# A change to a kernel

A Trainium2 kernel in raw Bass. Each change is traced through the code before it is run; then its result is given, and at the end why.

## The inputs

From the reference program:

~~~python
kernel_name = 'mk_xattn_ffn_d2_seqx_r4_553c8e'
~~~

The reference program's inputs, by name, type and shape:

~~~text
x: float32 [4, 512, 512]
ctx_2048: float32 [4, 512, 512]
mask_Bx1xS2_ff0: float32 [4, 1, 512]
L0_ffn_gate_w: float32 [64, 512]
L0_ffn_w_gate: float32 [64, 512, 352]
L0_ffn_w_up: float32 [64, 512, 352]
L0_ffn_w_down: float32 [64, 352, 512]
L0_ffn_sw_gate: float32 [512, 704]
L0_ffn_sw_up: float32 [512, 704]
L0_ffn_sw_down: float32 [704, 512]
L1_xattn_Wh: float32 [4, 128, 128]
L1_xattn_wg_w: float32 [512, 512]
L1_xattn_wo_w: float32 [512, 512]
L1_xattn_gn_gamma: float32 [512]
L1_xattn_gn_beta: float32 [512]
L1_ffn_router_w: float32 [16, 512]
L1_ffn_e_bias: float32 [16]
L1_ffn_gate_up_proj: float32 [16, 384, 512]
L1_ffn_down_proj: float32 [16, 512, 192]
L1_ffn_shared_gate_w: float32 [192, 512]
L1_ffn_shared_up_w: float32 [192, 512]
L1_ffn_shared_down_w: float32 [512, 192]
~~~

## The kernel

This version passes the check below. Parts that the changes do not touch are left out, as marked.

~~~python
import numpy as np
import concourse.bass as bass
from concourse import mybir
from contextlib import ExitStack
F32 = mybir.dt.float32
BF16 = mybir.dt.bfloat16
I32 = mybir.dt.int32
U32 = mybir.dt.uint32
ALU = mybir.AluOpType
ACT = mybir.ActivationFunctionType
AX = mybir.AxisListType
P = 128
B = 4
S = 512
D = 512
T = B * S
NT = T // P
KC = D // P
TB = S // P
LN_EPS = 1e-5
# ... lines 21 to 25 left out
E0, K0, I0, CAP = 64, 6, 352, 64
E1, K1, I1 = 16, 4, 192
IS0, IS1 = 2 * I0, I1
NH, HD = 4, 128
N_TILES0 = E0 * CAP // P
N_TILES1 = T * K1 // P + E1
# ... lines 32 to 38 stand in the diff
def chunks(width):
    return [(c, min(P, width - c)) for c in range(0, width, P)]
class Chain:
    def __init__(self, eng, sem):
        self.eng, self.sem, self.n = eng, sem, 0
    def __call__(self, ins):
        ins.then_inc(self.sem, 1)
        self.n += 1
        self.eng.wait_ge(self.sem, self.n)
class Program:
    def __init__(self, nc, dram, ctx):
        self.nc, self.dram, self.ctx, self.sems = nc, dram, ctx, []
        self.bank = [ctx.enter_context(nc.psum_tensor(f"bank{i}", [P, 512], F32)) for i in range(8)]
        self.x = self.sb(ctx, "x_res", [P, NT, D])
        self.xnT = None
        self.const = self.sb(ctx, "const", [P, C_ALL])
        self.up = self.sb(ctx, "up", [P, P], BF16)
        self.ones = self.sb(ctx, "ones", [P, P], BF16)
        self.tile_expert = self.sb(ctx, "tile_expert", [P, N_TILES1], I32)
        self.ident = self.const[:, C_ID:C_ID + P]
    def sb(self, ctx, name, shape, dt=F32):
        return ctx.enter_context(self.nc.sbuf_tensor(name, shape, dt))
    def hold_xnT(self, ctx, name):
        self.xnT = self.sb(ctx, name, [P, KC, T])
    def sem(self, name):
        self.sems.append(self.nc.alloc_semaphore(name=name))
        return self.sems[-1]
# ... lines 66 to 69 left out
def rsqrt_steps(nc, link, out, var, sd, tmp):
    link(nc.vector.reciprocal(out, sd))
    link(nc.vector.tensor_tensor(tmp, out, out, ALU.mult))
    link(nc.vector.tensor_tensor(tmp, tmp, var, ALU.mult))
    link(nc.vector.tensor_scalar(tmp, tmp, -0.5, 1.5, ALU.mult, ALU.add))
    link(nc.vector.tensor_tensor(out, out, tmp, ALU.mult))
def cross_attention(pg):
    nc, x, bank = pg.nc, pg.x, pg.bank
    with ExitStack() as ctx:
        def sb(name, shape, dt=F32):
            return pg.sb(ctx, "xa_" + name, shape, dt)
        c = sb("context", [P, NT, S])
        xh = sb("normed", [P, NT, D])
        mask = sb("mask", [P, B, S])
# ... lines 84 to 89 left out
        stats = sb("stats", [P, NT, 6])
        mv = sb("mv", [P, NT, 2])
        var = sb("var", [P, NT])
        sd = sb("sd", [P, NT])
        rs = sb("rs", [P, NT])
        tmp = sb("tmp", [P, NT])
# ... lines 96 to 106 left out
        var_ready = pg.sem("xa_var_ready")
        sd_ready = pg.sem("xa_sd_ready")
        normed = pg.sem("xa_normed")
# ... lines 110 to 113 left out
        turned = pg.sem("xa_turned")
        copied = pg.sem("xa_copied")
# ... lines 116 to 123 left out
        with nc.Block() as block:
# ... lines 125 to 234 left out
            def _(pe):
                def turn(n):
# ... lines 237 to 243 left out
                    last.then_inc(turned, 1)
                def multiply(n):
                    pe.wait_ge(copied, n + 1)
# ... lines 247 to 252 left out
                for n in range(NT):
                    if n % TB == 0 and n:
                        multiply(n - 1)
                    turn(n)
# ... lines 257 to 263 stand in the diff
        stats = pg.sb(ctx, name + "_stats", [P, NT, 6])
        mv = pg.sb(ctx, name + "_mv", [P, NT, 2])
        var = pg.sb(ctx, name + "_var", [P, NT])
        sd = pg.sb(ctx, name + "_sd", [P, NT])
        rs = pg.sb(ctx, name + "_rs", [P, NT])
        tmp = pg.sb(ctx, name + "_tmp", [P, NT])
        dve = pg.sem(name + "_dve")
        var_ready = pg.sem(name + "_var_ready")
        sd_ready = pg.sem(name + "_sd_ready")
        normed = pg.sem(name + "_normed")
# ... lines 274 to 280 stand in the diff
                link = Chain(v, dve)
                for n in range(NT):
                    last = nc.vector.bn_stats(stats[:, n, :], x[:, n, :])
                link(last)
                for n in range(NT):
                    last = nc.vector.bn_aggr(mv[:, n, :], stats[:, n, :])
                link(last)
                link(nc.vector.tensor_scalar(var[:], mv[:, :, 1], LN_EPS, None, ALU.add))
                nc.vector.tensor_copy(tmp[:], var[:]).then_inc(var_ready, 1)
                v.wait_ge(sd_ready, 1)
                rsqrt_steps(nc, link, rs[:], var[:], sd[:], tmp[:])
                for n in range(NT):
                    if n >= 4:
                        v.wait_ge(turned, n - 3)
# ... lines 295 to 299 left out
            def _(act):
                act.wait_ge(var_ready, 1)
                nc.scalar.activation(sd[:], var[:], ACT.Sqrt).then_inc(sd_ready, 1)
                for n in range(NT):
                    act.wait_ge(turned, n + 1)
                    nc.scalar.copy(pg.xnT[:, :, n * P:(n + 1) * P],
                                   bank[n % 4][:].rearrange("p (k t) -> p k t", k=KC)).then_inc(copied, 1)
            @block.tensor
            def _(pe):
                for n in range(NT):
                    pe.wait_ge(normed, n + 1)
                    if n >= 4:
                        pe.wait_ge(copied, n - 3)
                    for k in range(KC):
                        last = nc.tensor.transpose(bank[n % 4][:, k * P:(k + 1) * P], xh[:, n % 4, k * P:(k + 1) * P],
                                                   pg.ident)
                    last.then_inc(turned, 1)
            if rows is not None:
                @block.sync
                def _(sp):
# ... lines 320 to 334 stand in the diff
    parts = chunks(W)
    NP = len(parts)
    name = f"r{layer}_"
    groups = T // 512
    slot_list = dram[f"list{layer}"]
    n_slots = (N_TILES0 if first else N_TILES1) * P
    with ExitStack() as ctx:
        def sb(n, shape, dt=F32):
            return pg.sb(ctx, name + n, shape, dt)
        router = sb("router", [P, KC, E])
        if not first:
            gate_up = sb("gate_up", [P, KC, 2 * W])
            down = sb("down", [P, NP, D])
            silu = sb("silu", [P, 2, 512])
            hT = sb("hT", [P, NP, 512])
        bias = sb("bias", [P, E])
        logits = sb("logits", [P, NT, E])
        value = sb("value", [P, NT, E])
        top = sb("top", [P, NT, 8])
        top_at = sb("top_at", [P, NT, 8], U32)
        at = sb("at", [P, NT, 8])
        chosen = sb("chosen", [P, NT, K, E], BF16)
        work = sb("work", [P, 4, K, E])
        mask = sb("mask", [P, NT, E], BF16)
        before = sb("before", [P, NT + 1, E], BF16)
        pos = sb("pos", [P, NT, E])
        slot = sb("slot", [P, NT, K])
        kept = sb("kept", [P, NT, K])
        total = sb("total", [P, NT])
# ... lines 364 to 366 left out
        after = sb("after", [P, N_TILES1, E]) if not first else None
        tok = sb("tok", [P, NT, 1], I32)
        slots = sb("slots", [P, NT, K], I32)
# ... lines 370 to 372 left out
        router_in = pg.sem(name + "router_in")
# ... lines 374 to 378 left out
        logits_copied = pg.sem(name + "logits_copied")
        sig_ready = pg.sem(name + "sig_ready")
        shifted = pg.sem(name + "shifted")
        exp_ready = pg.sem(name + "exp_ready")
        masks_ready = pg.sem(name + "masks_ready")
        pos_ready = pg.sem(name + "pos_ready")
        slots_ready = pg.sem(name + "slots_ready")
        gated = pg.sem(name + "gated")
        silued = pg.sem(name + "silued")
        multiplied = pg.sem(name + "multiplied")
        downed = pg.sem(name + "downed")
        summed = pg.sem(name + "summed")
        now_ready = pg.sem(name + "now_ready")
        waited = pg.sem(name + "waited")
        x_stored = pg.sem(name + "x_stored")
        scattered = [pg.sem(f"{name}scattered{i}") for i in range(2)]
        with nc.Block() as block:
# ... lines 396 to 619 left out
            def _(pool):
# ... lines 621 to 639 left out
                pool.wait_ge(scattered[0], 16 * K * NT // 2)
                pool.wait_ge(scattered[1], 16 * K * NT // 2)
class Experts0:
    def __init__(self, pg, ctx):
        self.nc, self.dram = pg.nc, pg.dram
        self.full, self.rest = I0 // P, I0 % P
        self.gate_up = pg.sb(ctx, "e0_gate_up", [P, 2, 2, KC, 2 * I0])
        self.down = pg.sb(ctx, "e0_down", [P, 2, 2, self.full, D])
        self.down_rest = pg.sb(ctx, "e0_down_rest", [self.rest, 2, 2, D])
        self.gu_in = [[pg.sem(f"e0_gu_in{i}_{e}") for e in range(2)] for i in range(2)]
        self.down_in = [pg.sem(f"e0_down_in{i}") for i in range(2)]
    def load_gate_up(self, sp, j, i, e):
        sp.dma_start(self.gate_up[:, i, e], self.dram["gate_up0"][j, :, e]).then_inc(self.gu_in[i][e], 16)
# ... lines 653 to 670 stand in the diff
        entries = sb("entries", [P, N, 2], I32)
        second = sb("second", [M, N, 2], I32)
        ids = [sb(f"ids{i}", [P, 1], I32) for i in range(2)]
        targets = [sb(f"targets{i}", [M, 2], I32) for i in range(2)]
        rows = [sb(f"rows{i}", [P, D]) for i in range(2)]
        xT = sb("xT", [P, KC, P])
        silu = sb("silu", [P, W])
# ... lines 678 to 688 stand in the diff
        rows_in = [pg.sem(f"e0_rows_in{i}") for i in range(2)]
        cleared = pg.sem("e0_cleared")
        added = [pg.sem(f"e0_added{e}") for e in range(2)]
# ... lines 692 to 694 left out
        gated = pg.sem("e0_gated")
        silued = pg.sem("e0_silued")
        h_ready = pg.sem("e0_h_ready")
        h_turned = pg.sem("e0_h_turned")
        hT_ready = pg.sem("e0_hT_ready")
# ... lines 700 to 712 stand in the diff
                def load_gate_up(j, i):
                    sp.wait_ge(gated, j - 1)
                    sp.wait_ge(gu_in[1 - i][1], (j - 2 + i) * 8 + 16)
                    weights.load_gate_up(sp, j, i, 0)
                    sp.wait_ge(down_in[i], (j - 2 - i) * 16 + 32)
                    weights.load_gate_up(sp, j, i, 1)
                def load_down(j, i):
                    sp.wait_ge(downed, j - 1)
                    if not (isinstance(j, int) and j == N - 1):
                        sp.wait_ge(gu_in[1 - i][0], (j + i) * 8 + 16)
                    weights.load_down(sp, j, i)
# ... lines 724 to 751 stand in the diff
                def gather(j, i):
                    if not (isinstance(j, int) and j < 2):
                        pool.wait_ge(rows_in[i], (j - i) * 8)
                    nc.gpsimd.tensor_copy(ids[i][:], entries[:, j, 0:1]).then_inc(ids_ready, 1)
# ... lines 756 to 758 left out
                    pool.sem_inc(waited, 1)
                    nc.gpsimd.indirect_dma_start(
                        out=rows[i][:], out_offset=None, in_=dram["rows"],
                        in_offset=bass.IndirectOffsetOnAxis(ap=ids[i][:, 0:1], axis=0),
                        bounds_check=T - 1, oob_is_err=False).then_inc(rows_in[i], 16)
# ... lines 764 to 800 left out
            def _(pe):
# ... lines 802 to 806 left out
                def gate(j, i):
# ... lines 808 to 818 left out
                    last.then_inc(gated, 1)
# ... lines 820 to 824 left out
                def go_down(j, i):
# ... lines 826 to 828 left out
                    for c, (o, w) in enumerate(parts):
                        for e in range(2):
                            r = slice(e * M, (e + 1) * M)
                            rhs = down[:, i, e, c, :] if c < full else down_rest[:, i, e, :]
# ... lines 833 to 881 stand in the diff
                    act.wait_ge(row_turned, j + 1)
                    nc.scalar.copy(xT[:], bank[2][:].rearrange("p (k t) -> p k t", k=KC)).then_inc(xT_ready, 1)
# ... lines 884 to 894 stand in the diff
                    nc.scalar.activation(y[i][:], bank[4][:], ACT.Copy,
                                         scale=entries[:, j, 1:2].bitcast(F32)).then_inc(y_ready, 1)
                def unit(u, last_unit=False):
# ... lines 898 to 916 stand in the diff
                    v.wait_ge(silued, j + 1)
                    nc.vector.tensor_tensor(h[:], silu[:], bank[1][:, 0:W], ALU.mult).then_inc(h_ready, 1)
                def copy_hT(j):
                    v.wait_ge(h_turned, j + 1)
# ... lines 921 to 952 stand in the diff
    piece = W // 2
    parts = [(0, piece), (piece, piece)]
    NP = len(parts)
    name = "e1_"
    with ExitStack() as ctx:
        def sb(n, shape, dt=F32):
            return pg.sb(ctx, name + n, shape, dt)
        gate_up = sb("gate_up", [P, 2, KC, 2 * W])
        down = sb("down", [piece, 2, NP, D])
        entries = sb("entries", [P, n_tiles, 2], I32)
        ids = [sb(f"ids{i}", [P, 1], I32) for i in range(2)]
        targets = [sb(f"targets{i}", [P, 1], I32) for i in range(2)]
        rows = [sb(f"rows{i}", [P, D]) for i in range(2)]
        xT = sb("xT", [P, 2, KC, P])
        silu = sb("silu", [P, 2, W])
        h = sb("h", [P, 2, W])
        hT = sb("hT", [P, NP, P])
# ... lines 970 to 981 left out
        gated = pg.sem(name + "gated")
        silued = pg.sem(name + "silued")
# ... lines 984 to 986 left out
        downed = pg.sem(name + "downed")
        y_ready = pg.sem(name + "y_ready")
        waited = pg.sem(name + "waited")
# ... lines 990 to 1006 left out
                def load_down(j, i, again):
                    w = expert(j)
                    if again:
                        sp.wait_ge(downed, done(j) - 2)
                        hold()
                    sp.dma_start(down[:, i], dram["down1"][w]).then_inc(down_in[i], 16)
# ... lines 1013 to 1177 left out
        summed = pg.sem("routed_summed")
        with nc.Block() as block:
            @block.sync
            def _(sp):
                for b in range(B):
                    for e in range(2):
                        sp.dma_start(y[e][:, TB * b:TB * b + TB, :], pg.dram[f"total0_{e}"][b * S:(b + 1) * S, :].rearrange(
                            "(n p) d -> p n d", p=P)).then_inc(fetched[b], 16)
            @block.vector
            def _(v):
                for b in range(B):
                    four = slice(TB * b, TB * b + TB)
                    v.wait_ge(fetched[b], 32)
                    nc.vector.tensor_tensor(x[:, four, :], x[:, four, :], y[0][:, four, :], ALU.add).then_inc(summed, 1)
                    v.wait_ge(summed, b + 1)
                    nc.vector.tensor_tensor(x[:, four, :], x[:, four, :], y[1][:, four, :], ALU.add)
def retention(pg):
    nc, x, xnT, bank, dram = pg.nc, pg.x, pg.xnT, pg.bank, pg.dram
# ... lines 1196 to 1202 left out
    nc, xnT, bank, dram = pg.nc, pg.xnT, pg.bank, pg.dram
    def sb(n, shape, dt=F32):
        return pg.sb(ctx, "rt_" + n, shape, dt)
# ... lines 1206 to 1224 left out
        def _(sp):
            def load(h, i, again):
                if again:
                    sp.wait_ge(projected, (h - 1) * 12)
                    sp.wait_ge(weighed, (h - 1) * TB)
                sp.dma_start(wh[i][:], dram["wh"][h]).then_inc(head_in[i], 16)
                sp.dma_start(cT[i][:], dram["contextT"][h]).then_inc(head_in[i], 16)
                sp.dma_start(decay[i][:], dram["decay"][h]).then_inc(head_in[i], 16)
            load(0, 0, False)
            load(1, 1, False)
            for h in range(2, NH):
                load(h, h % 2, True)
        @block.gpsimd
        def _(pool):
            nc.gpsimd.memset(aT[:], 1.0).then_inc(ones_ready, 1)
# ... lines 1240 to 1309 left out
    nc, x, xnT, bank, dram = pg.nc, pg.x, pg.xnT, pg.bank, pg.dram
    def sb(n, shape, dt=F32):
        return pg.sb(ctx, "ro_" + n, shape, dt)
# ... lines 1313 to 1318 left out
    stats = sb("stats", [P, NT, 6])
    mv = sb("mv", [P, NT, 2])
    var = sb("var", [P, NT])
    sd = sb("sd", [P, NT])
    rs = sb("rs", [P, NT])
    tmp = sb("tmp", [P, NT])
    wg_in, wo_in, gb_in = pg.sem("ro_wg_in"), pg.sem("ro_wo_in"), pg.sem("ro_gb_in")
    dve = pg.sem("ro_dve")
    var_ready, sd_ready = pg.sem("ro_var_ready"), pg.sem("ro_sd_ready")
    centred = pg.sem("ro_centred")
    scaled = pg.sem("ro_scaled")
    normed = pg.sem("ro_normed")
    gated = pg.sem("ro_gated")
    wy_ready = pg.sem("ro_wy_ready")
    turned = pg.sem("ro_turned")
    copied = pg.sem("ro_copied")
# ... lines 1335 to 1338 left out
        def _(sp):
            sp.dma_start(wg[:], dram["wg"]).then_inc(wg_in, 16)
            sp.dma_start(gamma[:], dram["gamma"]).then_inc(gb_in, 16)
            sp.dma_start(beta[:], dram["beta"]).then_inc(gb_in, 16)
            sp.dma_start(wo[:], dram["wo"]).then_inc(wo_in, 16)
        @block.gpsimd
        def _(pool):
            pool.wait_ge(gb_in, 32)
            for n in range(NT):
                pool.wait_ge(centred, n + 1)
                nc.gpsimd.tensor_tensor(o[:, n, :], o[:, n, :], gamma[:], ALU.mult).then_inc(scaled, 1)
                pool.wait_ge(scaled, n + 1)
                nc.gpsimd.tensor_tensor(o[:, n, :], o[:, n, :], beta[:], ALU.add).then_inc(normed, 1)
# ... lines 1352 to 1423 left out
def copy_rows(pg, rows, out):
    nc = pg.nc
    done = pg.sem("out_done")
    with nc.Block() as block:
        @block.sync
        def _(sp):
            for b in range(B):
                sp.dma_start(out[b * S:(b + 1) * S, :], rows[b * S:(b + 1) * S, :]).then_inc(done, 16)
            sp.wait_ge(done, 16 * B)
def store_x(pg, out):
    nc = pg.nc
    done = pg.sem("out_done")
    with nc.Block() as block:
        @block.sync
        def _(sp):
            for n in range(NT):
                sp.dma_start(out[n * P:(n + 1) * P, :], pg.x[:, n, :]).then_inc(done, 16)
            sp.wait_ge(done, 16 * NT)
STAGES = 4
def build(nc, dram, out):
    with ExitStack() as ctx:
        pg = Program(nc, dram, ctx)
# ... lines 1446 to 1457 stand in the diff
            with ExitStack() as scope:
                pg.hold_xnT(scope, "xnT1")
                layernorm(pg, "ln1")
# ... lines 1461 to 1467 stand in the diff
        else:
            store_x(pg, out)
def decay_table():
    gamma = (1.0 - 2.0 ** (-5.0 - np.arange(NH, dtype=np.float32))).astype(np.float32)
    at = np.arange(S, dtype=np.float32)
    expo = at[None, :] - at[:, None]
# ... lines 1474 to 1487 left out
def kernel(**inputs):
# ... lines 1489 to 1522 left out
    dram, sent = {}, {}
    for name, v in arrays.items():
        v = np.ascontiguousarray(v)
        sent[f"in_{name}"] = v
        dram[name] = nc.dram_tensor(f"in_{name}", v.shape, mybir.dt.from_np(v.dtype), kind="ExternalInput").ap()
    dram["rows"] = nc.dram_tensor("rows", (T, D), F32).ap()
    dram["turned_rows"] = nc.dram_tensor("turned_rows", (UNITS, P, KC, UNIT), F32).ap()
    for layer, tiles in ((0, N_TILES0), (1, N_TILES1)):
        dram[f"list{layer}"] = nc.dram_tensor(f"list{layer}", (tiles * P, 2), I32).ap()
    for e in range(2):
        dram[f"total0_{e}"] = nc.dram_tensor(f"total0_{e}", (T + P, D), F32).ap()
    dram["total1"] = nc.dram_tensor("total1", (T + P, D), F32).ap()
# ... lines 1535 to 1538 left out
~~~

## The check

Each version is built for the chip and then run in the instruction-level simulator with its race detector on. The run must end, and the outputs must be finite and agree with the reference within bounds. A version can fail by a data race, a semaphore race, a deadlock, NaN or inf, wrong values, a read of memory that it has not written, or a refusal by the build. The simulator fills memory that was never written with NaN and refuses most reads of bytes that still belong to an earlier tile. The race detector takes semaphore waits and drains, with what follows from them, as order. Queue order serves between TensorE's matmuls and transposes, except in the row-tile case below; on another engine it does not order a compute instruction's write after an earlier compute instruction's read, whatever the distance. It also counts as data races, when nothing orders them, two engines on one PSUM bank and 32-partition quadrant, reads included; two matmuls from different row tiles of one tiling mode into one bank and quadrant; and two Pool instructions in which different Q7 cores both read or both write the same 16 partitions, the cores being counted from each operand's start partition. A wait on an engine's compute instruction covers its earlier compute instructions. Most reads of SBUF or PSUM bytes last written under another tensor's name are refused, padding included.

## Change 1, to the kernel above

~~~diff
--- before.py
+++ after.py
@@ -32,7 +32,8 @@
 AHEAD = 2
 UNIT = 2 * P
 UNITS = T // UNIT
-STEP = N_TILES0 // UNITS
+UNITS0 = UNITS // 2
+STEP = N_TILES0 // (UNITS - UNITS0)
 SKIPPED = 1 << 20
 C_ID, C_UP, C_IOTA, C_TOK, C_START = 0, 128, 256, 320, 336
 C_ALL = C_START + N_TILES1
@@ -257,7 +258,7 @@
                     if n % TB:
                         multiply(n - 1)
                 multiply(NT - 1)
-def layernorm(pg, name, rows=None, turned_rows=None):
+def layernorm(pg, name, rows=None):
     nc, x, bank = pg.nc, pg.x, pg.bank
     with ExitStack() as ctx:
         xh = pg.sb(ctx, name + "_normed", [P, 4, D])
@@ -274,7 +275,6 @@
         turned = pg.sem(name + "_turned")
         copied = pg.sem(name + "_copied")
         stored = [pg.sem(f"{name}_stored{i}") for i in range(4)]
-        unit_stored = pg.sem(name + "_unit_stored")
         with nc.Block() as block:
             @block.vector
             def _(v):
@@ -320,15 +320,341 @@
                     for n in range(NT):
                         sp.wait_ge(normed, n + 1)
                         sp.dma_start(rows[n * P:(n + 1) * P, :], xh[:, n % 4, :]).then_inc(stored[n % 4], 16)
-                        if turned_rows is not None and n % 2:
-                            sp.wait_ge(copied, n + 1)
-                            sp.dma_start(turned_rows[n // 2],
-                                         pg.xnT[:, :, (n - 1) * P:(n + 1) * P]).then_inc(unit_stored, 16)
                     for i in range(4):
                         sp.wait_ge(stored[i], 16 * (NT // 4))
-                    if turned_rows is not None:
-                        sp.wait_ge(unit_stored, 16 * (NT // 2))
-def route(pg, layer, out=None, preload=None):
+class Shared0:
+    def __init__(self, pg, ctx):
+        self.pg, self.nc, self.parts = pg, pg.nc, chunks(IS0)
+        self.n = len(self.parts)
+        self.gate_up = pg.sb(ctx, "s0_gate_up", [P, KC, 2 * IS0])
+        self.down = pg.sb(ctx, "s0_down", [P, self.n, D])
+        self.silu = pg.sb(ctx, "s0_silu", [P, 2, UNIT])
+        self.hT = pg.sb(ctx, "s0_hT", [P, self.n, UNIT])
+        self.weights_in = pg.sem("s0_weights_in")
+        self.gated = pg.sem("s0_gated")
+        self.silued = pg.sem("s0_silued")
+        self.multiplied = pg.sem("s0_multiplied")
+        self.downed = pg.sem("s0_downed")
+        self.summed = pg.sem("s0_summed")
+        self.waited = pg.sem("s0_waited")
+    def load(self, sp):
+        sp.dma_start(self.gate_up[:], self.pg.dram["shared_gate_up0"]).then_inc(self.weights_in, 16)
+        for c, (o, w) in enumerate(self.parts):
+            sp.dma_start(self.down[0:w, c, :], self.pg.dram["shared_down0"][o:o + w, :]).then_inc(self.weights_in, 16)
+    def tensor(self, pe, u, piece, xT, xT_in, arrived):
+        nc, bank, n = self.nc, self.pg.bank, self.n
+        if piece < n:
+            c, (o, w) = piece, self.parts[piece]
+            if c == 0:
+                pe.wait_ge(xT_in, arrived)
+            elif c == 1:
+                pe.wait_ge(self.summed, 2 * u + 1)
+            else:
+                pe.wait_ge(self.multiplied, u * n + c - 1)
+            if w < P:
+                pe.sem_inc(self.waited, 1)
+            for half in range(2):
+                for k in range(KC):
+                    last = nc.tensor.matmul(bank[5 + c % 2][0:w, half * UNIT:(half + 1) * UNIT],
+                                            self.gate_up[:, k, half * IS0 + o:half * IS0 + o + w], xT[:, k, :],
+                                            start=(k == 0), stop=(k == KC - 1))
+            last.then_inc(self.gated, 1)
+        else:
+            t = piece - n
+            if t == 0:
+                pe.wait_ge(self.multiplied, u * n + n)
+            for c, (o, w) in enumerate(self.parts):
+                last = nc.tensor.matmul(bank[7 - t][:], self.hT[0:w, c, t * P:(t + 1) * P], self.down[0:w, c, :],
+                                        start=(c == 0), stop=(c == n - 1))
+            last.then_inc(self.downed, 1)
+    def scalar(self, act, u, piece):
+        if piece < self.n:
+            w = self.parts[piece][1]
+            act.wait_ge(self.gated, u * self.n + piece + 1)
+            self.nc.scalar.activation(self.silu[0:w, piece % 2, :], self.pg.bank[5 + piece % 2][0:w, 0:UNIT],
+                                      ACT.Silu).then_inc(self.silued, 1)
+    def vector(self, v, u, piece):
+        nc, bank, x = self.nc, self.pg.bank, self.pg.x
+        if piece < self.n:
+            w = self.parts[piece][1]
+            v.wait_ge(self.silued, u * self.n + piece + 1)
+            if piece == 0:
+                v.wait_ge(self.downed, 2 * u + 1)
+            nc.vector.tensor_tensor(self.hT[0:w, piece, :], self.silu[0:w, piece % 2, :],
+                                    bank[5 + piece % 2][0:w, UNIT:2 * UNIT], ALU.mult).then_inc(self.multiplied, 1)
+        else:
+            t = piece - self.n
+            v.wait_ge(self.downed, 2 * u + t + 2)
+            nc.vector.tensor_tensor(x[:, 2 * u + t, :], x[:, 2 * u + t, :], bank[7 - t][:],
+                                    ALU.add).then_inc(self.summed, 1)
+def route0(pg, experts, shared):
+    nc, x, bank, dram = pg.nc, pg.x, pg.bank, pg.dram
+    E, K = E0, K0
+    KEPT = UNITS0 * UNIT // P
+    with ExitStack() as ctx:
+        def sb(n, shape, dt=F32):
+            return pg.sb(ctx, "r0_" + n, shape, dt)
+        xnT = sb("xnT", [P, KC, (KEPT + TB) * P])
+        xh = sb("normed", [P, TB, D])
+        router = sb("router", [P, KC, E])
+        stats = sb("stats", [P, TB, 6])
+        mv = sb("mv", [P, NT, 2])
+        var = sb("var", [P, NT])
+        sd = sb("sd", [P, NT])
+        rs = sb("rs", [P, NT])
+        tmp = sb("tmp", [P, NT])
+        logits = sb("logits", [P, 2, TB, E])
+        value = sb("value", [P, TB, E])
+        top = sb("top", [P, TB, 8])
+        top_at = sb("top_at", [P, TB, 8], U32)
+        top_i = sb("top_i", [P, TB, K], I32)
+        at = sb("at", [P, TB, 8])
+        high = sb("high", [P, TB, K])
+        chosen = sb("chosen", [P, TB, K, E], BF16)
+        work = sb("work", [P, TB, K, E], BF16)
+        count = sb("count", [P, TB, E])
+        mask = sb("mask", [P, TB, E], BF16)
+        before = sb("before", [P, TB + 1, E], BF16)
+        place = sb("place", [P, TB, E], BF16)
+        slot = sb("slot", [P, TB, K])
+        kept = sb("kept", [P, TB, K])
+        total = sb("total", [P, TB])
+        slots = sb("slots", [P, NT, K], I32)
+        entries = sb("entries", [P, NT, K, 2], I32)
+        router_in = pg.sem("r0_router_in")
+        dve = pg.sem("r0_dve")
+        var_ready, sd_ready = pg.sem("r0_var_ready"), pg.sem("r0_sd_ready")
+        normed = pg.sem("r0_normed")
+        row_stored = [pg.sem(f"r0_row_stored{i}") for i in range(TB)]
+        unit_stored = [pg.sem(f"r0_unit_stored{i}") for i in range(TB // 2)]
+        turned, copied = pg.sem("r0_turned"), pg.sem("r0_copied")
+        routed = pg.sem("r0_routed")
+        logits_copied = pg.sem("r0_logits_copied")
+        masks_ready = pg.sem("r0_masks_ready")
+        placed = pg.sem("r0_placed")
+        shifted, exp_ready = pg.sem("r0_shifted"), pg.sem("r0_exp_ready")
+        slots_ready = pg.sem("r0_slots_ready")
+        scattered = pg.sem("r0_scattered")
+        def column(n):
+            return n * P if n < KEPT else (KEPT + n % TB) * P
+        def half(b):
+            return slice(b % 2 * TB * E, (b % 2 + 1) * TB * E)
+        with nc.Block() as block:
+            @block.sync
+            def _(sp):
+                sp.dma_start(router[:], dram["router0"]).then_inc(router_in, 16)
+                shared.load(sp)
+                for b in range(B):
+                    for n in range(TB * b, TB * b + TB):
+                        sp.wait_ge(normed, n + 1)
+                        sp.dma_start(dram["rows"][n * P:(n + 1) * P, :], xh[:, n % TB, :]).then_inc(row_stored[n % TB], 16)
+                    for n in range(TB * b, TB * b + TB, 2):
+                        if n >= KEPT:
+                            sp.wait_ge(copied, n + 2)
+                            sp.dma_start(dram["turned_rows"][n // 2], xnT[:, :, column(n):column(n) + UNIT]
+                                         ).then_inc(unit_stored[n % TB // 2], 16)
+                    if b < 2:
+                        experts.preload(sp, b)
+                for i in range(TB):
+                    sp.wait_ge(row_stored[i], 16 * B)
+                    if i % 2 == 0:
+                        sp.wait_ge(unit_stored[i // 2], 16 * (NT - KEPT) // TB)
+            @block.gpsimd
+            def _(pool):
+                for n in range(NT):
+                    if n % TB == 0:
+                        pool.wait_ge(slots_ready, n // TB + 1)
+                    for k in range(K):
+                        nc.gpsimd.indirect_dma_start(
+                            out=dram["list0"], out_offset=bass.IndirectOffsetOnAxis(ap=slots[:, n, k:k + 1], axis=0),
+                            in_=entries[:, n, k, :], in_offset=None, bounds_check=N_TILES0 * P - 1,
+                            oob_is_err=False).then_inc(scattered, 16)
+                pool.wait_ge(scattered, 16 * K * NT)
+            @block.tensor
+            def _(pe):
+                def turn(n):
+                    pe.wait_ge(normed, n + 1)
+                    if n >= 2:
+                        pe.wait_ge(copied, n - 1)
+                    for k in range(KC):
+                        last = nc.tensor.transpose(bank[n % 2][:, k * P:(k + 1) * P], xh[:, n % TB, k * P:(k + 1) * P],
+                                                   pg.ident)
+                    last.then_inc(turned, 1)
+                def choose(n):
+                    pe.wait_ge(copied, n + 1)
+                    at = half(n // TB).start + n % TB * E
+                    for k in range(KC):
+                        last = nc.tensor.matmul(bank[2][:, at:at + E], xnT[:, k, column(n):column(n) + P],
+                                                router[:, k, :], start=(k == 0), stop=(k == KC - 1))
+                    if n % TB == TB - 1:
+                        last.then_inc(routed, 1)
+                def turn_batch(b):
+                    if b >= 2:
+                        pe.wait_ge(logits_copied, b - 1)
+                    turn(TB * b)
+                    for n in range(TB * b + 1, TB * b + TB):
+                        turn(n)
+                        choose(n - 1)
+                    choose(TB * b + TB - 1)
+                def place_batch(b):
+                    pe.wait_ge(masks_ready, b + 1)
+                    nc.tensor.matmul(bank[3][:, half(b)], pg.up[:], mask[:], start=True, stop=False)
+                    nc.tensor.matmul(bank[3][:, half(b)], pg.ones[:], before[:, 0:TB, :], start=False,
+                                     stop=True).then_inc(placed, 1)
+                pe.wait_ge(router_in, 16)
+                turn_batch(0)
+                pe.wait_ge(shared.weights_in, 16 * (shared.n + 1))
+                for b in range(B):
+                    for piece in range(STEP):
+                        shared.tensor(pe, b, piece, xnT[:, :, b * UNIT:(b + 1) * UNIT], copied, 2 * b + 2)
+                        if piece == 2:
+                            place_batch(b)
+                        if piece == 3 and b + 1 < B:
+                            turn_batch(b + 1)
+            @block.scalar
+            def _(act):
+                def root(b):
+                    act.wait_ge(var_ready, b + 1)
+                    nc.scalar.activation(sd[:, TB * b:TB * b + TB], var[:, TB * b:TB * b + TB],
+                                         ACT.Sqrt).then_inc(sd_ready, 1)
+                def copies(b):
+                    for n in range(TB * b, TB * b + TB):
+                        act.wait_ge(turned, n + 1)
+                        if n >= KEPT + TB and n % 2 == 0:
+                            act.wait_ge(unit_stored[n % TB // 2], 16 * ((n - KEPT) // TB))
+                        nc.scalar.copy(xnT[:, :, column(n):column(n) + P],
+                                       bank[n % 2][:].rearrange("p (k t) -> p k t", k=KC)).then_inc(copied, 1)
+                    act.wait_ge(routed, b + 1)
+                    nc.scalar.copy(logits[:, b % 2], bank[2][:, half(b)].rearrange("p (n e) -> p n e", e=E)
+                                   ).then_inc(logits_copied, 1)
+                root(0)
+                copies(0)
+                for b in range(B):
+                    for piece in range(STEP):
+                        shared.scalar(act, b, piece)
+                        if piece == 1 and b + 1 < B:
+                            root(b + 1)
+                        if piece == 3:
+                            if b + 1 < B:
+                                copies(b + 1)
+                            act.wait_ge(shifted, b + 1)
+                            nc.scalar.activation(value[:], value[:], ACT.Exp)
+                            nc.scalar.activation(top[:], top[:], ACT.Exp).then_inc(exp_ready, 1)
+            @block.vector
+            def _(v):
+                link = Chain(v, dve)
+                def measure(b):
+                    tiles = range(TB)
+                    for n in tiles:
+                        last = nc.vector.bn_stats(stats[:, n, :], x[:, TB * b + n, :])
+                    link(last)
+                    for n in tiles:
+                        last = nc.vector.bn_aggr(mv[:, TB * b + n, :], stats[:, n, :])
+                    link(last)
+                    four = slice(TB * b, TB * b + TB)
+                    nc.vector.tensor_scalar(var[:, four], mv[:, four, 1], LN_EPS, None, ALU.add).then_inc(var_ready, 1)
+                def normalise(b):
+                    four = slice(TB * b, TB * b + TB)
+                    v.wait_ge(sd_ready, b + 1)
+                    rsqrt_steps(nc, link, rs[:, four], var[:, four], sd[:, four], tmp[:, four])
+                    for n in range(TB * b, TB * b + TB):
+                        if b:
+                            v.wait_ge(turned, n - TB + 1)
+                            v.wait_ge(row_stored[n % TB], 16 * b)
+                        nc.vector.tensor_scalar(xh[:, n % TB, :], x[:, n, :], mv[:, n, 0:1], rs[:, n:n + 1],
+                                                ALU.subtract, ALU.mult).then_inc(normed, 1)
+                iota = pg.const[:, C_IOTA:C_IOTA + E]
+                def rank(b):
+                    v.wait_ge(logits_copied, b + 1)
+                    for n in range(TB):
+                        last = nc.vector.max(top[:, n, :], logits[:, b % 2, n, :])
+                    link(last)
+                    for n in range(TB):
+                        last = nc.vector.max_index(top_at[:, n, :], top[:, n, :], logits[:, b % 2, n, :])
+                    link(last)
+                    link(nc.vector.tensor_copy(at[:], top_at[:]))
+                def choose():
+                    for n in range(TB):
+                        last = nc.vector.tensor_tensor(chosen[:, n], at[:, n, 0:K].unsqueeze(2).to_broadcast([P, K, E]),
+                                                       iota.unsqueeze(1).to_broadcast([P, K, E]), ALU.is_equal)
+                    link(last)
+                def count_choices():
+                    for n in range(TB):
+                        last = nc.vector.tensor_reduce(count[:, n, :], chosen[:, n].rearrange("p k e -> p e k"), AX.X,
+                                                       ALU.add)
+                    link(last)
+                    link(nc.vector.tensor_copy(mask[:], count[:]))
+                    link(nc.vector.tensor_copy(before[:, 0, :], before[:, TB, :]))
+                    for n in range(TB):
+                        ins = nc.vector.tensor_tensor(before[:, n + 1, :], before[:, n, :], mask[:, n, :], ALU.add)
+                        if n < TB - 1:
+                            link(ins)
+                    ins.then_inc(masks_ready, 1)
+                def shift(b):
+                    link(nc.vector.tensor_tensor(value[:], logits[:, b % 2], top[:, :, 0:1].to_broadcast([P, TB, E]),
+                                                 ALU.subtract))
+                    link(nc.vector.tensor_copy(total[:], top[:, :, 0]))
+                    nc.vector.tensor_tensor(top[:], top[:], total[:].unsqueeze(2).to_broadcast([P, TB, 8]),
+                                            ALU.subtract).then_inc(shifted, 1)
+                def weigh_places(b):
+                    v.wait_ge(placed, b + 1)
+                    link(nc.vector.tensor_scalar(place[:], bank[3][:, half(b)].rearrange("p (n e) -> p n e", e=E),
+                                                 float(CAP), None, ALU.min))
+                    for n in range(TB):
+                        last = nc.vector.tensor_tensor(work[:, n], chosen[:, n],
+                                                       place[:, n, :].unsqueeze(1).to_broadcast([P, K, E]), ALU.mult)
+                    link(last)
+                def find_slots(b):
+                    four = slice(TB * b, TB * b + TB)
+                    for n in range(TB):
+                        last = nc.vector.tensor_reduce(slot[:, n, :], work[:, n], AX.X, ALU.add)
+                    link(last)
+                    nc.vector.tensor_scalar(kept[:], slot[:], float(CAP), None, ALU.is_lt)
+                    link(nc.vector.tensor_scalar(top_i[:], top_at[:, :, 0:K].bitcast(I32), 1, None,
+                                                 ALU.logical_shift_right))
+                    link(nc.vector.tensor_copy(high[:], top_i[:]))
+                    link(nc.vector.scalar_tensor_tensor(out=slot[:], in0=slot[:], scalar=float(N_TILES0), in1=high[:],
+                                                        op0=ALU.mult, op1=ALU.add))
+                    link(nc.vector.tensor_scalar(top_i[:], top_at[:, :, 0:K].bitcast(I32), 1, None, ALU.bitwise_and))
+                    link(nc.vector.tensor_copy(high[:], top_i[:]))
+                    link(nc.vector.scalar_tensor_tensor(out=slot[:], in0=high[:], scalar=float(CAP * N_TILES0),
+                                                        in1=slot[:], op0=ALU.mult, op1=ALU.add))
+                    link(nc.vector.tensor_tensor(slot[:], slot[:], kept[:], ALU.mult))
+                    link(nc.vector.tensor_scalar(kept[:], kept[:], float(-SKIPPED), float(SKIPPED), ALU.mult, ALU.add))
+                    link(nc.vector.tensor_tensor(slot[:], slot[:], kept[:], ALU.add))
+                    nc.vector.tensor_copy(slots[:, four, :], slot[:])
+                    v.wait_ge(exp_ready, b + 1)
+                    link(nc.vector.tensor_reduce(total[:], value[:], AX.X, ALU.add))
+                    link(nc.vector.reciprocal(total[:], total[:]))
+                    nc.vector.tensor_tensor(entries[:, four, :, 1].bitcast(F32), top[:, :, 0:K],
+                                            total[:].unsqueeze(2).to_broadcast([P, TB, K]),
+                                            ALU.mult).then_inc(slots_ready, 1)
+                v.sem_inc(shared.summed, 1)
+                v.sem_inc(shared.downed, 1)
+                measure(0)
+                normalise(0)
+                nc.vector.memset(before[:, TB, :], 0.0)
+                for n in range(NT):
+                    nc.vector.tensor_copy(entries[:, n, :, 0], pg.const[:, C_TOK + n:C_TOK + n + 1].to_broadcast([P, K]))
+                for b in range(B):
+                    rank(b)
+                    shared.vector(v, b, 0)
+                    choose()
+                    shared.vector(v, b, 1)
+                    count_choices()
+                    if b + 1 < B:
+                        measure(b + 1)
+                    shared.vector(v, b, 2)
+                    if b + 1 < B:
+                        normalise(b + 1)
+                    shift(b)
+                    shared.vector(v, b, 3)
+                    weigh_places(b)
+                    shared.vector(v, b, 4)
+                    find_slots(b)
+                    for piece in range(5, STEP):
+                        shared.vector(v, b, piece)
+def route1(pg, out, layer=1, preload=None):
     nc, x, xnT, bank, dram = pg.nc, pg.x, pg.xnT, pg.bank, pg.dram
     first = layer == 0
     E, K, W = (E0, K0, 0) if first else (E1, K1, IS1)
@@ -653,18 +979,16 @@
     def load_down(self, sp, j, i):
         sp.dma_start(self.down[:, i], self.dram["down0"][j]).then_inc(self.down_in[i], 16)
         sp.dma_start(self.down_rest[:, i], self.dram["down_rest0"][j]).then_inc(self.down_in[i], 16)
-    def preload(self, sp):
-        for j in range(2):
-            for e in range(2):
-                self.load_gate_up(sp, j, j, e)
-            self.load_down(sp, j, j)
-def experts_and_shared0(pg, weights):
-    nc, x, bank, dram = pg.nc, pg.x, pg.bank, pg.dram
+    def preload(self, sp, j):
+        for e in range(2):
+            self.load_gate_up(sp, j, j, e)
+        self.load_down(sp, j, j)
+def experts_and_shared0(pg, weights, shared):
+    nc, bank, dram = pg.nc, pg.bank, pg.dram
     gate_up, down, down_rest, gu_in, down_in = (weights.gate_up, weights.down, weights.down_rest, weights.gu_in,
                                                 weights.down_in)
     full, W, M, N = weights.full, I0, CAP, N_TILES0
-    parts, s_parts = chunks(W), chunks(IS0)
-    NC = len(s_parts)
+    parts = chunks(W)
     with ExitStack() as ctx:
         def sb(n, shape, dt=F32):
             return pg.sb(ctx, "e0_" + n, shape, dt)
@@ -678,11 +1002,7 @@
         h = sb("h", [P, W])
         hT = sb("hT", [P, len(parts), P])
         y = [sb(f"y{i}", [P, D]) for i in range(2)]
-        s_gate_up = sb("s_gate_up", [P, KC, 2 * IS0])
-        s_down = sb("s_down", [P, NC, D])
         s_xT = sb("s_xT", [P, KC, UNIT])
-        s_silu = sb("s_silu", [P, 2, UNIT])
-        s_hT = sb("s_hT", [P, NC, UNIT])
         entries_in = pg.sem("e0_entries_in")
         ids_ready = pg.sem("e0_ids_ready")
         targets_ready = pg.sem("e0_targets_ready")
@@ -700,13 +1020,7 @@
         downed = pg.sem("e0_downed")
         y_ready = pg.sem("e0_y_ready")
         waited = pg.sem("e0_waited")
-        s_weights_in = pg.sem("e0_s_weights_in")
         s_xT_in = pg.sem("e0_s_xT_in")
-        s_gated = pg.sem("e0_s_gated")
-        s_silued = pg.sem("e0_s_silued")
-        s_multiplied = pg.sem("e0_s_multiplied")
-        s_downed = pg.sem("e0_s_downed")
-        s_summed = pg.sem("e0_s_summed")
         with nc.Block() as block:
             @block.sync
             def _(sp):
@@ -724,28 +1038,24 @@
                 lines = dram["list0"].rearrange("(p t) c -> p t c", p=P)
                 sp.dma_start(entries[:], lines).then_inc(entries_in, 16)
                 sp.dma_start(second[:], lines[M:P]).then_inc(entries_in, 16)
-                sp.dma_start(s_xT[:], dram["turned_rows"][0]).then_inc(s_xT_in, 16)
-                sp.dma_start(s_gate_up[:], dram["shared_gate_up0"]).then_inc(s_weights_in, 16)
-                for c, (o, w) in enumerate(s_parts):
-                    sp.dma_start(s_down[0:w, c, :], dram["shared_down0"][o:o + w, :]).then_inc(s_weights_in, 16)
+                sp.dma_start(s_xT[:], dram["turned_rows"][UNITS0]).then_inc(s_xT_in, 16)
                 load_gate_up(2, 0)
                 load_gate_up(3, 1)
                 load_down(2, 0)
-                def unit(u):
-                    j = u * STEP
-                    load_gate_up(j + 4, 0)
-                    load_down(j + 3, 1)
-                    sp.wait_ge(s_gated, (u + 1) * NC)
-                    sp.dma_start(s_xT[:], dram["turned_rows"][u + 1]).then_inc(s_xT_in, 16)
-                    load_gate_up(j + 5, 1)
-                    load_down(j + 4, 0)
-                    load_gate_up(j + 6, 0)
-                    load_down(j + 5, 1)
-                    load_gate_up(j + 7, 1)
-                    load_down(j + 6, 0)
+                def unit(u, last_unit=False):
+                    j = u * STEP + 4
+                    for r in range(0, STEP if not last_unit else STEP - 4, 2):
+                        load_gate_up(j + r, 0)
+                        load_down(j + r - 1, 1)
+                        if r == STEP - 4:
+                            sp.wait_ge(shared.gated, (u + UNITS0 + 1) * shared.n)
+                            sp.dma_start(s_xT[:], dram["turned_rows"][u + UNITS0 + 1]).then_inc(s_xT_in, 16)
+                        load_gate_up(j + r + 1, 1)
+                        load_down(j + r, 0)
                 unit(0)
-                with sp.Fori(1, UNITS - 1) as u:
+                with sp.Fori(1, UNITS - UNITS0 - 1) as u:
                     unit(u)
+                unit(UNITS - UNITS0 - 1, True)
                 load_down(N - 1, 1)
             @block.gpsimd
             def _(pool):
@@ -833,49 +1143,19 @@
                             last = nc.tensor.matmul(bank[4][r, :], hT[0:w, c, r], rhs,
                                                     start=(c == 0), stop=(c == len(parts) - 1))
                     last.then_inc(downed, 1)
-                def shared_chunk(u, c):
-                    o, w = s_parts[c]
-                    if c == 0:
-                        pe.wait_ge(s_xT_in, u * 16 + 16)
-                    elif c == 1:
-                        pe.wait_ge(s_summed, 2 * u + 1)
-                    else:
-                        pe.wait_ge(s_multiplied, u * NC + c - 1)
-                    if w < P:
-                        pe.sem_inc(waited, 1)
-                    for half in range(2):
-                        for k in range(KC):
-                            last = nc.tensor.matmul(bank[5 + c % 2][0:w, half * UNIT:(half + 1) * UNIT],
-                                                    s_gate_up[:, k, half * IS0 + o:half * IS0 + o + w], s_xT[:, k, :],
-                                                    start=(k == 0), stop=(k == KC - 1))
-                    last.then_inc(s_gated, 1)
-                def shared_down(u, n):
-                    if n == 0:
-                        pe.wait_ge(s_multiplied, u * NC + NC)
-                    for c, (o, w) in enumerate(s_parts):
-                        last = nc.tensor.matmul(bank[7 - n][:], s_hT[0:w, c, n * P:(n + 1) * P], s_down[0:w, c, :],
-                                                start=(c == 0), stop=(c == NC - 1))
-                    last.then_inc(s_downed, 1)
-                def shared(u, piece):
-                    if piece < NC:
-                        shared_chunk(u, piece)
-                    else:
-                        shared_down(u, piece - NC)
                 def unit(u, last_unit=False):
                     for r in range(STEP):
                         j = u * STEP + r
                         gate(j, r % 2)
-                        shared(u, 2 * r)
+                        shared.tensor(pe, u + UNITS0, r, s_xT, s_xT_in, u * 16 + 16)
                         turn_h(j)
                         if not (last_unit and r == STEP - 1):
                             turn_rows(j + 1, 1 - r % 2)
-                        shared(u, 2 * r + 1)
                         go_down(j, r % 2)
                 turn_rows(0, 0)
-                pe.wait_ge(s_weights_in, 16 * (NC + 1))
-                with pe.Fori(0, UNITS - 1) as u:
+                with pe.Fori(0, UNITS - UNITS0 - 1) as u:
                     unit(u)
-                unit(UNITS - 1, True)
+                unit(UNITS - UNITS0 - 1, True)
             @block.scalar
             def _(act):
                 def copy_xT(j):
@@ -884,11 +1164,6 @@
                 def silus(j):
                     act.wait_ge(gated, j + 1)
                     nc.scalar.activation(silu[:], bank[0][:, 0:W], ACT.Silu).then_inc(silued, 1)
-                def shared_silu(u, c):
-                    w = s_parts[c][1]
-                    act.wait_ge(s_gated, u * NC + c + 1)
-                    nc.scalar.activation(s_silu[0:w, c % 2, :], bank[5 + c % 2][0:w, 0:UNIT],
-                                         ACT.Silu).then_inc(s_silued, 1)
                 def store(j, i):
                     act.wait_ge(downed, j + 1)
                     act.wait_ge(sums_done, j + 1)
@@ -898,19 +1173,16 @@
                     for r in range(STEP):
                         j = u * STEP + r
                         silus(j)
-                        if 2 * r < NC:
-                            shared_silu(u, 2 * r)
+                        shared.scalar(act, u + UNITS0, r)
                         if not (last_unit and r == STEP - 1):
                             copy_xT(j + 1)
-                        if 2 * r + 1 < NC:
-                            shared_silu(u, 2 * r + 1)
                         store(j, r % 2)
                 act.wait_ge(entries_in, 32)
                 act.sem_inc(y_ready, 1)
                 copy_xT(0)
-                with act.Fori(0, UNITS - 1) as u:
+                with act.Fori(0, UNITS - UNITS0 - 1) as u:
                     unit(u)
-                unit(UNITS - 1, True)
+                unit(UNITS - UNITS0 - 1, True)
             @block.vector
             def _(v):
                 def multiply(j):
@@ -921,32 +1193,13 @@
                     nc.vector.tensor_copy(hT[:, 0:full, :], bank[3][:, 0:full * P].rearrange("p (c t) -> p c t", c=full))
                     w = parts[full][1]
                     nc.vector.tensor_copy(hT[0:w, full, :], bank[3][0:w, full * P:(full + 1) * P]).then_inc(hT_ready, 1)
-                def shared_multiply(u, c):
-                    w = s_parts[c][1]
-                    v.wait_ge(s_silued, u * NC + c + 1)
-                    if c == 0:
-                        v.wait_ge(s_downed, 2 * u + 1)
-                    nc.vector.tensor_tensor(s_hT[0:w, c, :], s_silu[0:w, c % 2, :], bank[5 + c % 2][0:w, UNIT:2 * UNIT],
-                                            ALU.mult).then_inc(s_multiplied, 1)
-                def shared_add(u, n):
-                    v.wait_ge(s_downed, 2 * u + n + 2)
-                    at = u * 2 + n
-                    nc.vector.tensor_tensor(x[:, at, :], x[:, at, :], bank[7 - n][:], ALU.add).then_inc(s_summed, 1)
-                def shared(u, piece):
-                    if piece < NC:
-                        shared_multiply(u, piece)
-                    else:
-                        shared_add(u, piece - NC)
                 v.sem_inc(h_ready, 1)
-                v.sem_inc(s_summed, 1)
-                v.sem_inc(s_downed, 1)
-                with v.Fori(0, UNITS) as u:
+                with v.Fori(0, UNITS - UNITS0) as u:
                     for r in range(STEP):
                         j = u * STEP + r
                         multiply(j)
-                        shared(u, 2 * r)
+                        shared.vector(v, u + UNITS0, r)
                         copy_hT(j)
-                        shared(u, 2 * r + 1)
 def expert_tiles1(pg, total):
     nc, bank, dram = pg.nc, pg.bank, pg.dram
     n_tiles, W = N_TILES1, I1
@@ -1446,12 +1699,9 @@
         cross_attention(pg)
         if STAGES > 1:
             with ExitStack() as weights:
-                experts = Experts0(pg, weights)
-                with ExitStack() as scope:
-                    pg.hold_xnT(scope, "xnT0")
-                    layernorm(pg, "ln0", rows=dram["rows"], turned_rows=dram["turned_rows"])
-                    route(pg, 0, preload=experts.preload)
-                experts_and_shared0(pg, experts)
+                experts, shared = Experts0(pg, weights), Shared0(pg, weights)
+                route0(pg, experts, shared)
+                experts_and_shared0(pg, experts, shared)
             add_routed(pg)
             pg.clear_semaphores()
         if STAGES > 2:
@@ -1461,7 +1711,7 @@
                 retention(pg)
                 if STAGES > 3:
                     layernorm(pg, "ln2", rows=dram["rows"])
-                    route(pg, 1, dram["total1"])
+                    route1(pg, dram["total1"])
         if STAGES > 3:
             expert_tiles1(pg, dram["total1"])
             copy_rows(pg, dram["total1"], out)
~~~

### Trace

1. Hunks in order:
   - Constants: `UNITS0 = 4`, and `STEP` becomes 32 // 4 = 8.
   - `layernorm` loses `turned_rows` and `unit_stored`.
   - New `Shared0`: weights, `silu`, `hT`, seven semaphores, banks 5, 6 and 7.
   - New `route0`: layernorm, routing and shared units 0 to 3 in one block, banks 0 to 3 besides.
   - `route` becomes `route1`.
   - `Experts0.preload` takes `j`.
   - `experts_and_shared0` uses `shared`, with one piece per tile for units 4 to 7; its `sp`, PE, ACT and DVE loops change.
   - `build` calls the new functions.

2. Piece count. `chunks(704)` gives five widths of 128 and one of 64, so `n` = 6. With two down pieces that is 8 = `STEP`. UNITS = 8, split into 4 units in each block. The unit pieces fill the tiles exactly.

3. Space, in bytes per partition.
   - Base: x 32768, const 1664, up and ones 512, tile_expert 320, so 35264.
   - Experts0: 45056 + 16384 + 8192 = 69632. Shared0: 22528 + 12288 + 2048 + 6144 = 43008. The running total is 147904.
   - route0: xnT 24576, xh 8192, chosen and work 6144, logits 2048, the rest about 7100, so about 48100.
   - The sum is near 196000, against about 208 KiB = 212992 usable by the Trainium skill's SBUF page. It fits with more than 16 KB spare.

4. Can a bank be shared badly in `shared.tensor`? Chunk c uses bank 5 + c % 2; the downs use banks 7 and 6.
   - c = 2 waits `multiplied` u*6 + 1, so chunk 0 has left bank 5.
   - c = 1 waits `summed` 2u + 1. With the initial `v.sem_inc`, u = 1 needs 3: both adds of unit 0, including the read of bank 6.
   - The first down waits `multiplied` u*6 + 6, so bank 6 is free for the second down.
   - `hT` piece 0 waits `downed` 2u + 1: 1, 3, 5, 7.
   - At the hand-over `downed` and `summed` stand at 1 + 8 = 9, which is what u = 4 asks.

5. Banks 0 to 3 in `route0`.
   - `turn(n)` waits `copied` n - 1, so tile n - 2 is out of bank n % 2.
   - Bank 2: could `choose` of batch 1 write one half while ACT copies the other? `turn_batch(1)` follows `place_batch(0)`, which waits `masks_ready` 1. DVE gives that after `logits_copied` 1, so ACT has finished.
   - Bank 3: `place_batch(1)` waits `masks_ready` 2, given after the linked read in `weigh_places(0)`.
   - The `start` of each `choose` clears bits in the whole bank, but every earlier group there is complete, so no partial sum is lost.

6. Buffers in `route0`.
   - `xh` slot n % 4 is rewritten after `turned` n - 3 and `row_stored` 16*b; both readers are covered.
   - `xnT` columns 8 to 11 are reused by tiles 12 to 15. Tile 12 waits `unit_stored[0]` 16 and tile 14 waits `unit_stored[1]` 16. The `choose` reads precede `turn(12)` on the PE, and ACT waits `turned` 13.
   - The final `unit_stored` waits are 16*8//4 = 32, for two stores each (n = 8, 12 and 10, 14).
   - `turned_rows` 4 to 7 are written, and the experts read 4, then u + 5 = 5, 6, 7.

7. DVE write after read with no link: the last `entries` instruction reads `top`, and `rank(b + 1)` writes `top`. Is it ordered? Piece 5 increments `multiplied` later on the same queue, the PE waits u*6 + 6 before its down, and DVE piece 6 waits that `downed`. The chain covers the earlier read. `kept`, read beside a later write of `slot`, is covered by the next links. `mask` and `before` are rewritten only after DVE waited `placed`.

8. Does a shared add spoil a layernorm input? Batch b adds into tiles 2b and 2b + 1; `normalise(b + 1)` has already read up to tile 4b + 7. The final batch adds 6 and 7. Units 4 to 7 then add 8 to 15.

9. Deadlock in `route0`, batch b.
   - DVE goes rank, 0, choose, 1, count, measure, 2, normalise, shift, 3.
   - ACT goes 0, 1, root, 2, 3, copies, shifted, Exp. `root` needs `measure`, which precedes DVE piece 2. DVE piece 3 needs ACT piece 3, which precedes `copies`.
   - PE `turn_batch(b + 1)` needs `normalise`, before any DVE wait on `placed`, and `place_batch` has been issued by then.
   - `sp` issues all four row stores before its `copied` waits. No cycle appears.

10. Slot arithmetic. List row = p*32 + t, with t = e >> 1 and p = (e & 1)*64 + pos. The code gives pos*32 + (e >> 1) + (e & 1)*2048, which matches. `place` is cut at 64 before bf16, so it is exact; 64 fails `is_lt`. `before` per partition stays at or below 16, also exact.

11. Expert loads.
   - Unit 0 brings gate_up 4 to 11 and down 3 to 10. `load_down(7, 1)` waits `gu_in[0][0]` 8*8 + 16 = 80, five loads, met.
   - Middle, unit 2: tiles 20 to 27.
   - Last, r = 0 and 2: gate_up 28 to 31, down 27 to 30, then 31. `load_down(30, 0)` waits 256, sixteen loads, met.
   - The `s_xT` reload at r = 4 waits `shared.gated` 30, piece 5 at tile 5. `load_gate_up(8, 0)` before it already waits for tile 6, so nothing stalls. PE then waits 32 at tile 8.

12. Scatter: 96 DMAs on one semaphore, waited only at the full 1536, so partial completions cannot mislead. `entries` column 0 and `slots` precede the instruction that increments `slots_ready`.

13. Open places: the filling of unused `list0` rows lies in left-out lines (cross attention or the old route), as do Pool's loop bounds and the strictness of `up`. The matmul takes `mask[:]` in three dims to a flat 256-column output; element counts agree. None shows a fault in print.

14. Weighing. No printed line yields a fault. The riskiest new access is the reuse of `xnT` columns 8 to 11 under the unit stores, closed by `act.wait_ge(unit_stored[n % TB // 2], ...)`. The forecast is a pass, with the unseen list filling as the main doubt.

Verdict before the run: it passes the check (chance of passing: 77 in 100).

### Result

The version passed the check.

## Why change 1 passed

A near version failed with a semaphore race:

~~~text
SemaphoreRace: Activation (I-1578) waits for semaphore $147 r0_unit_stored >= 16, which can be met by SP (I-719) (incremented it to 16) and also by SP (I-721) (incremented it to 32): on hardware the wait may pass after either.
~~~

From that version to this one:

~~~diff
--- before.py
+++ after.py
@@ -427,5 +427,5 @@
         normed = pg.sem("r0_normed")
         row_stored = [pg.sem(f"r0_row_stored{i}") for i in range(TB)]
-        unit_stored = pg.sem("r0_unit_stored")
+        unit_stored = [pg.sem(f"r0_unit_stored{i}") for i in range(TB // 2)]
         turned, copied = pg.sem("r0_turned"), pg.sem("r0_copied")
         routed = pg.sem("r0_routed")
@@ -453,10 +453,11 @@
                             sp.wait_ge(copied, n + 2)
                             sp.dma_start(dram["turned_rows"][n // 2], xnT[:, :, column(n):column(n) + UNIT]
-                                         ).then_inc(unit_stored, 16)
+                                         ).then_inc(unit_stored[n % TB // 2], 16)
                     if b < 2:
                         experts.preload(sp, b)
                 for i in range(TB):
                     sp.wait_ge(row_stored[i], 16 * B)
-                sp.wait_ge(unit_stored, 16 * (NT - KEPT) // 2)
+                    if i % 2 == 0:
+                        sp.wait_ge(unit_stored[i // 2], 16 * (NT - KEPT) // TB)
             @block.gpsimd
             def _(pool):
@@ -521,5 +522,5 @@
                         act.wait_ge(turned, n + 1)
                         if n >= KEPT + TB and n % 2 == 0:
-                            act.wait_ge(unit_stored, 16 * ((n - TB - KEPT) // 2 + 1))
+                            act.wait_ge(unit_stored[n % TB // 2], 16 * ((n - KEPT) // TB))
                         nc.scalar.copy(xnT[:, :, column(n):column(n) + P],
                                        bank[n % 2][:].rearrange("p (k t) -> p k t", k=KC)).then_inc(copied, 1)
~~~

The easiest place to break is the reuse of `xnT` columns 8 to 11. `sp` sends them to `turned_rows` in DMAs for n = 8 and n = 10, and ACT overwrites them at tiles 12 to 15.

In the near version both DMAs incremented one `unit_stored`, and ACT waited >= 16 before tile 12. The message says that wait can be met by SP (I-719) or SP (I-721), likely the n = 8 and n = 10 stores.

The passing version keeps `unit_stored[n % TB // 2]`: n = 8 and 12 on [0], n = 10 and 14 on [1]. ACT waits `16 * ((n - KEPT) // TB)` = 16 on its own semaphore. The store for n = 12 waits `copied` 14, so it cannot start until ACT has passed the wait; n = 14 waits 16 likewise. Only one increment can meet each wait.

The deciding rule, an intermediate wait that no uncounted and unordered increment can help meet, comes from the message. The Trainium skill's DMA page gives the chip side: two DMAs in flight sharing a semaphore can fill the count by partial engine completions, so it asks for one semaphore per slot in flight. Harm from the near version on a chip was not run.

The kernel before the change also shared one `unit_stored`, but waited only for its total, `16 * (NT // 2)`, which needs every store.

The trace in hindsight. The forecast was right. Step 6 decided it, and step 14 named the reuse of columns 8 to 11 and its wait. Step 6 gave the split semaphores and values of 16, but did not say why one shared semaphore would fail, nor that `copied` 14 holds back the n = 12 store. Step 12 used the full-total argument for `scattered` only.

The space sum (196016 bytes by recount), the `shared` counts, the expert loads and the final waits of 32 all stand. Step 13 left the filling of `list0`, Pool's loop bounds and the strictness of `up` to left-out lines; the pass settles them for the check's inputs only.

To carry over. When a change adds a wait on part of a DMA stream so that a buffer slot can be reused, check that every increment the wait does not count is ordered after the wait or after the increments it counts; a semaphore that was sound for a wait on the total may not be.
